# A change to a kernel

A Trainium2 kernel in Tile for eight cores. Each change is traced through the code before it is run; then its result is given, and at the end why.

## The inputs

From the reference program:

~~~python
kernel_name = 'mk_hybrid_d1_jaxref_r4_7e269e'
~~~

The reference program's inputs, by name, type and shape, before any split over the cores:

~~~text
L0_attn_a_x: bfloat16 [2, 2048, 256]
L0_attn_a_W_attn: bfloat16 [256, 768]
L0_attn_a_W_proj: bfloat16 [256, 256]
L0_attn_b_Wq: bfloat16 [256, 256]
L0_attn_b_bq: bfloat16 [256]
L0_attn_b_Wk: bfloat16 [256, 256]
L0_attn_b_bk: bfloat16 [256]
L0_attn_b_Wv: bfloat16 [256, 256]
L0_attn_b_bv: bfloat16 [256]
L0_attn_b_Wo: bfloat16 [256, 256]
L0_attn_b_bo: bfloat16 [256]
L0_attn_b_gamma: bfloat16 [256]
L0_attn_b_beta: bfloat16 [256]
L0_ffn_w1: bfloat16 [1024, 256]
L0_ffn_b1: bfloat16 [1024]
L0_ffn_w2: bfloat16 [256, 1024]
L0_ffn_b2: bfloat16 [256]
~~~

## The kernel

This version passes the check below. Parts that the changes do not touch are left out, as marked.

~~~python
import numpy as np
from concourse import bass, mybir
ALU = mybir.AluOpType
ACTF = mybir.ActivationFunctionType
AX = mybir.AxisListType
BF = mybir.dt.bfloat16
F32 = mybir.dt.float32
I32 = mybir.dt.int32
ALL = [list(range(8))]
EPS = 1e-5
SAFE = 1e30
NEG = -1e30
BACKLOG = 1.2
LAG = 1
def input_shard_spec():
    every = ("core_a", "core_b", "hbm")
    group = ("core_b", "hbm")
    return {
        "L0_attn_b_Wq": (None, group),
        "L0_attn_b_Wk": (None, group),
        "L0_attn_b_Wv": (None, group),
        "L0_attn_b_bq": (group,),
# ... lines 23 to 27 left out
def _decay_table():
    nums = np.linspace(0.0, 1.0, 512 - 16 + 1, dtype=np.float32)
    vals = 1.0 - np.power(nums, np.float32(1.0 / np.e))
    vals = np.concatenate([np.ones(15, np.float32), vals]).astype(np.float32)
    dist = np.arange(640)[None, :] - np.arange(128)[:, None]
    return np.where(dist >= 0, vals[np.clip(dist, 0, 511)], 0.0)
def _bf16(a):
    import ml_dtypes
    return np.ascontiguousarray(a.astype(ml_dtypes.bfloat16))
class Layer:
    pass
def kernel(tc, ins, outs):
    nc = tc.nc
    out = outs[0]
    x = ins["L0_attn_a_x"]
    key = np.arange(128)[:, None]
    qry = np.arange(128)[None, :]
    d_decay = nc.inline_tensor(_bf16(_decay_table()), name="c_decay")
    consts = np.concatenate(
# ... lines 47 to 55 left out
    d_consts = nc.inline_tensor(_bf16(consts), name="c_masks")
    pads = np.isin(np.arange(128) % 32, (16, 17)).astype(np.float32)[:, None]
    d_padk = nc.inline_tensor(pads, name="c_padk")
    with (
        tc.sbuf_pool(name="const", bufs=1) as cp,
        tc.sbuf_pool(name="big", bufs=1) as bp,
        tc.sbuf_pool(name="work", bufs=3) as wp,
        tc.sbuf_pool(name="probs", bufs=6) as pp,
        tc.psum_pool(name="ps_s", bufs=3) as ps_s,
        tc.psum_pool(name="ps_acc", bufs=1) as ps_acc,
        tc.psum_pool(name="ps_m", bufs=1) as ps_m,
    ):
        free_s = [True]
        mbank = ps_m.tile([128, 2, 256], F32, name="mbank")
        turn = [0]
        def mtile(shape, dt, name):
            if free_s[0]:
                return ps_s.tile(shape, dt, name=name, tag="s")
            turn[0] ^= 1
            a = mbank[0 : shape[0], turn[0], :]
            if dt is BF:
                a = a.bitcast(BF)
            a = a[:, 0 : int(np.prod(shape[1:]))]
            if len(shape) == 2:
                return a
            names = "abc"[: len(shape) - 1]
            return a.rearrange(
                f"p ({' '.join(names)}) -> p {' '.join(names)}",
                **{k: v for k, v in zip(names, shape[1:])},
            )
        pid = nc.sync.partition_id()
        x_own = cp.tile([128, 4, 256], BF, name="x_own")
# ... lines 88 to 93 left out
        for b in range(2):
            nc.sync.dma_start(
                out=x_own[64 * b : 64 * b + 64, 0, :], in_=xsrc[b][:, 0, :]
            )
        cst = cp.tile([128, 640], BF, name="cst")
        nc.scalar.dma_start(out=cst[:], in_=d_consts[:, :])
        decay2 = cp.tile([128, 512], BF, name="decay2")
# ... lines 101 to 103 left out
        padk = cp.tile([128, 1], F32, name="padk")
        nc.scalar.dma_start(out=padk[:], in_=d_padk[:, :])
        A, B = Layer(), Layer()
        A.name, B.name = "A", "B"
        grp = pid % 4
        A.wc = cp.tile([128, 2, 3, 64], BF, name="wcA")
# ... lines 110 to 114 left out
        for b in range(2):
            nc.sync.dma_start(
                out=x_own[64 * b : 64 * b + 64, 1:4, :], in_=xsrc[b][:, 1:4, :]
            )
        decay = cp.tile([128, 640], BF, name="decay")
# ... lines 120 to 122 left out
        w1s = cp.tile([128, 256], BF, name="w1s")
        nc.sync.dma_start(out=w1s[:], in_=ins["L0_ffn_w1"][:, :])
        w2s = cp.tile([128, 256], BF, name="w2s")
# ... lines 126 to 130 left out
        mhalf = cp.tile([128, 4], F32, name="mhalf")
        onesden = cp.tile([128, 32], BF, name="onesden")
        ones = cp.tile([128, 128], BF, name="ones")
        chk = cp.tile([128, 8], F32, name="chk")
        brow = cp.tile([128, 1536], BF, name="brow")
        yt = cp.tile([128, 16, 32], BF, name="yt")
        for L in (A, B):
            L.wqk = cp.tile([128, 2, 2, 4, 32], BF, name="wqk" + L.name)
            L.bias = cp.tile([128, 2], F32, name="bias" + L.name)
            L.qT = bp.tile([128, 2048], BF, name="qT" + L.name)
            L.kT = bp.tile([128, 2048], BF, name="kT" + L.name)
            L.v = bp.tile([128, 16, 4, 32], BF, name="v" + L.name)
            L.wo = cp.tile([128, 4, 256], BF, name="wo" + L.name)
        def cleared():
            nc.vector.memset(mhalf[:], -0.5)
            nc.gpsimd.memset(brow[:], 0.0)
            nc.gpsimd.memset(A.wo[:], 0.0)
            nc.gpsimd.memset(B.wo[:], 0.0)
            nc.vector.memset(A.wqk[:], 0.0)
            nc.vector.memset(onesden[:, 0:16], 0.0)
            nc.vector.memset(onesden[:, 16:32], 1.0)
            nc.vector.memset(A.bias[:, 0:1], 0.0)
            nc.vector.memset(A.v[:], 0.0)
            nc.vector.memset(ones[:], 1.0)
            nc.vector.memset(B.wqk[:], 0.0)
            nc.vector.memset(B.v[:], 1.0)
            nc.vector.memset(yt[:], 0.0)
        def padded_weights(L):
            for s in range(2):
                nc.vector.tensor_copy(
                    L.wqk[:, :, s, :, 0:16],
                    L.wc[:, :, s, :].rearrange("p a (h i) -> p a h i", h=4),
                )
        def stats_of(xs):
            n = len(xs)
            st = wp.tile([128, 4, 6], F32, name="st", bufs=4)
            mv = wp.tile([128, 4, 2], F32, name="mv", bufs=4)
            for i, v in enumerate(xs):
                nc.vector.bn_stats(st[:, i, :], v)
                nc.vector.bn_aggr(mv[:, i, :], st[:, i, :])
            r = wp.tile([128, 4], F32, name="rstd", bufs=4)
            ve = wp.tile([128, 4], F32, name="vareps", bufs=4)
            nc.vector.tensor_scalar(ve[:, 0:n], mv[:, 0:n, 1], EPS, None, op0=ALU.add)
            nc.gpsimd.tensor_tensor(r[:, 0:n], ve[:, 0:n], mhalf[:, 0:n], op=ALU.pow)
            return mv, r
        def normed(v, mv, r, i, dt=BF):
            z = wp.tile([128, 256], dt, name="z" + ("" if dt is BF else "f"))
            nc.vector.tensor_scalar(
                z[:], v, mv[:, i, 0:1], r[:, i : i + 1], op0=ALU.subtract, op1=ALU.mult
            )
            return z
        def transposed(zs):
            pt = mtile([128, len(zs), 2, 128], BF, "pt")
            for i, z in enumerate(zs):
                for a in range(2):
                    nc.tensor.transpose(pt[:, i, a, :], z[:, a * 128 : a * 128 + 128], ident)
            return pt
        def pause(t):
            if not free_s[0]:
                yield t
        def packed(zs, pt, evac=None):
            zv = zs.rearrange("p (b g) a t -> p b g a t", b=2)
            for b in range(2):
                src = pt[:, :, 64 * b : 64 * b + 64]
                if evac == "act" or b == 1 and evac == "both":
                    nc.scalar.copy(zv[:, b, 0], src)
                else:
                    nc.vector.tensor_copy(zv[:, b, 0], src)
            for b in range(2):
                (nc.gpsimd if evac == "act" else nc.vector).tensor_copy(
                    zv[:, b, 1:4].rearrange("p g a t -> p g (a t)"),
                    zv[:, b, 0:1]
                    .rearrange("p g a t -> p g (a t)")
                    .broadcast_to([128, 3, 128]),
                )
        def send_z(xs, tag):
            n = len(xs)
            mv, r = stats_of(xs)
            zs = bp.tile([128, n, 8, 2, 64], BF, name="zs" + tag, tag=f"zs{n}{tag[0]}")
            zr = bp.tile([128, n, 2, 8, 64], BF, name="zr" + tag, tag=f"zr{n}{tag[0]}")
            yield 0.45 * n + 0.9
            z = [normed(v, mv, r, i) for i, v in enumerate(xs)]
            yield 0.35 * n + 0.2
            for i in range(n):
                yield (
                    lambda: transposed([z[i]]),
                    lambda pt: packed(zs[:, i], pt[:, 0]),
                )
            with tc.collective(replica_groups=ALL, shared_outs=[zr[:]], sems=1) as cc:
                inc = 0
                for i in range(n):
                    inc += cc.remote_dma_broadcast_einops(
                        zr[:, i],
                        zs[:, i],
                        remote_sem=cc.sems[0],
                        rearrange="R p S a t -> S p a R t",
                    )
                cc.wait_inc(cc.sems[0], inc, acquire=[zr[:]])
            return zr
        def qkv(L, zr, i, j, first=False):
            w = 512 if first else 256
            def product(s, o):
                ps = mtile([128, w], F32, "psqk")
                for a in range(2):
                    nc.tensor.matmul(
                        ps[:],
                        lhsT=L.wqk[:, a, s].rearrange("p h i -> p (h i)"),
                        rhs=zr[:, i, a, o // 64 : (o + w) // 64],
                        start=a == 0,
                        stop=a == 1,
                    )
                return ps
            def biased(s, o, ps):
                d = (L.qT, L.kT)[s][:, j * 512 + o : j * 512 + o + w]
                if s == 0 and (first or L is A and j < 3):
                    nc.scalar.activation(
                        d, ps[:], ACTF.Identity, bias=L.bias[:, s : s + 1], scale=1.0
                    )
                else:
                    nc.vector.tensor_scalar(d, ps[:], L.bias[:, s : s + 1], None, op0=ALU.add)
            def values():
                pv = mtile([128, 4, 64], F32, "psv")
                for t in range(4):
                    for a in range(2):
                        nc.tensor.matmul(
                            pv[:, t, :],
                            lhsT=zr[:, i, a, 2 * t : 2 * t + 2, :].rearrange("p r t -> p (r t)"),
                            rhs=L.wc[:, a, 2, :],
                            start=a == 0,
                            stop=a == 1,
                        )
                return pv
            def kept(pv):
                o = L.v[:, 4 * j : 4 * j + 4, :, 0:16]
                src = pv[:].rearrange("p t (h i) -> p t h i", h=4)
                if L is A:
                    nc.vector.tensor_copy(o, src)
                else:
                    nc.vector.tensor_tensor(
                        o,
                        src,
                        bv_bc[:]
                        .rearrange("p (o h i) -> p o h i", o=1, h=4)
                        .broadcast_to([128, 4, 4, 16]),
                        op=ALU.add,
                    )
            for o in range(0, 512, w):
                for s in range(2):
                    yield lambda: product(s, o), lambda ps: biased(s, o, ps)
            yield values, kept
        def finish(acc, y, chk):
            T = wp.tile([128, 16, 32], F32, name="T", bufs=2)
            nc.vector.transpose(T[:].rearrange("p c i -> p (c i)"), acc)
            rec = wp.tile([128, 16], F32, name="rec")
            nc.vector.reciprocal(rec[:], T[:, :, 16])
            nc.vector.tensor_tensor(
                yt[:, :, 0:16],
                T[:, :, 0:16],
                rec[:].rearrange("p (c o) -> p c o", o=1).broadcast_to([128, 16, 16]),
                op=ALU.mult,
            )
            nc.vector.transpose(y[:], yt[:].rearrange("p c i -> p (c i)"))
            both = wp.tile([128, 16], F32, name="both")
            nc.vector.scalar_tensor_tensor(
                both[:], T[:, :, 16], 1.0, rec[:], op0=ALU.mult, op1=ALU.add, accum_out=chk
            )
        class Chunk:
            def __init__(self, L, qc, chk):
                self.L, self.qc, self.chk = L, qc, chk
                self.y = bp.tile([128, 512], BF, name=f"y{L.name}{qc}")
                d = 4 * qc
                tiles = [[k] for k in range(d)] + [[d], [d + 1, d + 3], [d + 2]]
                heavy = [t for t in tiles if t[0] >= d - 4 * (L is A)]
                light = [t for t in tiles if t not in heavy]
                order = sorted(
# ... lines 306 to 308 left out
                self.units = [Unit(self, t) for _, t in order]
                self.units[0].first = self.units[-1].last = True
                assert self.units[0].segs[0].off == 0
        class Seg:
            pass
        class Unit:
            def __init__(self, c, kts):
                self.c, self.segs, self.w = c, [], 0
                self.first = self.last = False
                q0 = 4 * c.qc
                for kt in kts:
# ... lines 320 to 324 left out
                    g.band, g.o = 0, 0
                    if c.L is A and kt >= q0 - 4:
                        g.o = 0 if g.diag else (q0 - kt) * 128
                        g.band = g.w if g.diag else min(512, 640 - g.o)
                    self.w += g.w
                    self.segs.append(g)
                self.diag = self.segs[0].diag
                self.band = sum(g.band for g in self.segs)
                self.S, self.P, self.PD = [None, None], [None, None], [None, None]
            def scores(self):
                L, c = self.c.L, self.c
                for p in range(2):
                    self.S[p] = ps_s.tile([128, 2, 512], F32, name="S", tag="s")
                for g in self.segs:
                    for h in range(4):
                        nc.tensor.matmul(
                            self.S[h // 2][:, h % 2, g.pos : g.pos + g.w],
                            lhsT=L.kT[32 * h : 32 * h + 32, g.kt * 128 : g.kt * 128 + 128],
                            rhs=L.qT[32 * h : 32 * h + 32, c.qc * 512 + g.off : c.qc * 512 + 512],
                            start=True,
                            stop=not (g.diag and L is A),
                        )
                    if g.diag and L is A:
                        for h in range(4):
                            nc.tensor.matmul(
                                self.S[h // 2][:, h % 2, g.pos : g.pos + 128],
                                lhsT=ident,
                                rhs=neg_kq,
                                start=False,
                                stop=True,
                            )
            def exp(self, p):
                w, n = self.w, self.band
                now[0] += 0.07 + w * 2 * 0.82e-3
                P = self.P[p] = pp.tile([128, 2, 512], BF, name="P")
                nc.scalar.activation(P[:, :, 0:w], self.S[p][:, :, 0:w], ACTF.Exp, scale=0.25)
                if self.diag and self.c.L is B:
                    busy(0.07 + 0.14 * len(self.segs))
                    for g in self.segs:
                        m = P[:, :, g.pos : g.pos + 128]
                        nc.vector.tensor_tensor(m, m, tri2, op=ALU.mult)
                if n:
                    busy(0.05 + n * 2 * 0.55e-3)
                    PD = self.PD[p] = pp.tile([128, 2, 512], BF, name="PD")
                    t = decay2 if len(self.segs) == 2 else decay[:, self.segs[0].o :]
                    nc.vector.tensor_tensor(
                        PD[:, :, 0:n],
                        P[:, :, 0:n],
                        t[:, 0:n].rearrange("p (o q) -> p o q", o=1).broadcast_to([128, 2, n]),
                        op=ALU.mult,
                    )
            def weigh(self):
                L, c = self.c.L, self.c
                if self.first:
                    c.acc = ps_acc.tile([128, 512], F32, name="acc", tag="acc")
                for g in self.segs:
                    last = self.last and g is self.segs[-1]
                    for h in range(4):
                        nc.tensor.matmul(
                            c.acc[32 * h : 32 * h + 32, g.off : 512],
                            lhsT=onesden[:] if L is A else L.v[:, g.kt, h, :],
                            rhs=self.P[h // 2][:, h % 2, g.pos : g.pos + g.w],
                            start=self.first,
                            stop=last and not g.band,
                            skip_group_check=True,
                        )
                    if g.band:
                        for h in range(4):
                            nc.tensor.matmul(
                                c.acc[32 * h : 32 * h + 32, g.off : g.off + g.band],
                                lhsT=L.v[:, g.kt, h, :],
                                rhs=self.PD[h // 2][:, h % 2, g.pos : g.pos + g.band],
                                start=False,
                                stop=last,
                                skip_group_check=True,
                            )
                if self.last:
                    busy(2.1)
                    finish(c.acc[:], c.y, c.chk)
        def shift_by_max(L, qc):
            for t in range(4):
                q0 = qc * 512 + t * 128
                M = wp.tile([128, 4, 32], BF, name="M", bufs=1)
                nc.vector.memset(M[:], 0.0)
                for h in range(4):
                    nb = q0 // 512 + 1
                    mx = wp.tile([128, 4], F32, name="mx", bufs=1)
                    for kb in range(nb):
                        w = min(512, q0 + 128 - kb * 512)
                        S = mtile([128, 512], F32, "Sm")
# ... lines 415 to 421 left out
                        T = wp.tile([128, 512], F32, name="Tm", bufs=1)
# ... lines 423 to 433 left out
                    m = wp.tile([128, 1], F32, name="m1", bufs=1)
# ... lines 435 to 452 left out
        def redo(c):
            L = c.L
            shift_by_max(L, c.qc)
            acc = wp.tile([128, 512], F32, name="acc_redo", bufs=1)
            nc.vector.memset(acc[:], 0.0)
            for u in [g for u in c.units for g in u.segs]:
                w, kt = u.w, u.kt
                P = wp.tile([128, 4, 512], BF, name="P_redo", bufs=1)
                for h in range(4):
                    S = mtile([128, 512], F32, "S_redo")
# ... lines 463 to 484 left out
                if u.band:
                    n = u.band
                    PD = wp.tile([128, 4, 512], BF, name="PD_redo", bufs=1)
# ... lines 488 to 507 left out
            c2 = wp.tile([128, 1], F32, name="c2", bufs=1)
            finish(acc[:], c.y, c2[:])
        def send_y(chunks, tag):
            n = len(chunks)
            yr = bp.tile([128, 8, n, 64], BF, name="yr" + tag, tag=f"yr{n}")
            with tc.collective(replica_groups=ALL, shared_outs=[yr[:]], sems=1) as cc:
                inc = 0
                for i, c in enumerate(chunks):
# ... lines 516 to 520 left out
                    )
                cc.wait_inc(cc.sems[0], inc, acquire=[yr[:]])
            return yr
        def project(L, yr, i):
# ... lines 525 to 546 left out
        def hidden(z_t, R0, n, bias):
            ph = mtile([128, n, 128], F32, "ph")
            for q in range(n):
                R = R0 + q
# ... lines 551 to 567 left out
        def front(L, chunks, hp, tag, last=False):
# ... lines 569 to 572 left out
            for i, c in enumerate(chunks):
                c.xa = bp.tile([128, 256], F32, name=f"xa_{c.qc}", tag=f"xa_{c.qc}")
# ... lines 575 to 584 left out
                else:
                    t = wp.tile([128, 256], F32, name="yo")
# ... lines 587 to 592 left out
                u = wp.tile([128, 256], F32, name="yn")
# ... lines 594 to 603 left out
            zt = wp.tile([128, 2, 2, 128], BF, name="zt", bufs=2)
# ... lines 605 to 616 left out
            for i in range(n):
                for R in range(0, 8, 2):
                    yield (
                        lambda: hidden(zt[:, i], R, 2, False),
                        lambda ph: nc.vector.tensor_tensor(
# ... lines 622 to 625 left out
                            .broadcast_to([128, 2, 128]),
                            op=ALU.add,
                        ),
                    )
        def gelu(hp, n, tag):
            yield from pause(0.5)
            hT = bp.tile([128, n, 8, 128], BF, name="hT" + tag, tag=f"hT{n}")
            nc.scalar.activation(
                hT[:].rearrange("p n r t -> p (n r t)"),
                hp.rearrange("p n r t -> p (n r t)"),
                ACTF.Gelu,
            )
            now[0] += 2.56 + 0.85 * n
            return hT
        def back(chunks, outs_, hT):
            def product(i):
                po = mtile([128, 256], F32, "po")
                nc.tensor.matmul(
                    po[:], lhsT=ones[:], rhs=brow[:, 1024:1280], start=True, stop=False
                )
                for R in range(8):
                    nc.tensor.matmul(
                        po[:],
                        lhsT=hT[:, i, R, :],
                        rhs=wT[:, :, 256 + 32 * R : 256 + 32 * R + 32],
                        start=False,
                        stop=R == 7,
                    )
                return po
            for i, c in enumerate(chunks):
                yield (
                    lambda: product(i),
                    lambda po: nc.vector.tensor_tensor(outs_[i], c.xa[:], po[:], op=ALU.add),
                )
        def hidden_rows(n, tag):
            return bp.tile([128, n, 8, 128], BF, name="hp" + tag, tag=f"hp{n}")
        def end_a(chunks, hp, tag, last=False):
            for c in chunks:
                c.x2 = bp.tile([128, 256], F32, name=f"x2_{c.qc}", tag=f"x2_{c.qc}")
                c.x2b = bp.tile([128, 256], F32, name=f"x2b_{c.qc}", tag=f"x2b_{c.qc}")
            hT = hp if last else (yield from gelu(hp, len(chunks), "A" + tag))
            yield from back(chunks, [c.x2[:] for c in chunks], hT)
            zr = yield from send_z([c.x2[:] for c in chunks], "B" + tag)
            for c in chunks:
                nc.gpsimd.tensor_tensor(c.x2b[:], c.x2[:], bet[:], op=ALU.add)
            yield from pause(1.7 + 0.75 * len(chunks))
            while not have_b:
                yield 0.5
            for i, c in enumerate(chunks):
                yield from qkv(B, zr, i, c.qc)
                ready.add(c.qc)
        def end_b(chunks, hp, tag, flags=False, last=False):
            n = len(chunks)
            w = 258 if flags else 256
            x4 = bp.tile([128, n, w], BF, name="x4" + tag, tag=f"x4{n}")
            og = bp.tile([128, 8, n, w], BF, name="og" + tag, tag=f"og{n}")
            if flags:
                ok = wp.tile([128, 8], BF, name="ok", bufs=1)
                nc.vector.tensor_scalar(ok[:], chk[:], SAFE, None, op0=ALU.is_lt)
                with nc.allow_low_precision("counts up to eight"):
                    nc.vector.tensor_reduce(
                        x4[:, 0, 256:257], ok[:], axis=AX.X, op=ALU.add
                    )
                nc.vector.memset(x4[:, 0, 257:258], 0.0)
            hT = hp if last else (yield from gelu(hp, n, "B" + tag))
            yield from back(chunks, [x4[:, i, 0:256] for i in range(n)], hT)
            yield from pause(0.5)
            with tc.collective(replica_groups=ALL, shared_outs=[og[:]], sems=1) as cc:
                inc = 0
                for i in range(n):
                    inc += cc.remote_dma_broadcast_einops(
                        og[:, :, i], x4[:, i, :], remote_sem=cc.sems[0], repeat="R p f -> S p R f"
                    )
                cc.wait_inc(cc.sems[0], inc, acquire=[og[:]])
            for i, c in enumerate(chunks):
                j = c.qc
                for b in range(2):
                    eng = nc.scalar if free_s[0] and b == 1 else nc.sync
                    eng.dma_start(
                        out=out[b, j * 512 : j * 512 + 512, :].rearrange(
# ... lines 706 to 708 left out
                    )
            return og
        def signs(w, tag):
            lt = wp.tile([128, 256], BF, name="lt" + tag, bufs=1)
            nc.vector.tensor_scalar(lt[:], w[:], 0.0, None, op0=ALU.is_lt)
            sg = wp.tile([128, 256], BF, name="sg" + tag, bufs=1)
            nc.vector.scalar_tensor_tensor(
                sg[:], w[:], 0.0, lt[:], op0=ALU.is_gt, op1=ALU.subtract
            )
            return sg
        def abs_sum(w, tag):
            al = wp.tile([128, 1], F32, name="al" + tag, bufs=1)
            nc.vector.tensor_reduce(
                al[:], w[:], axis=AX.X, op=ALU.add, apply_absolute_value=True
            )
            return al
        def run(gen):
            while True:
                try:
                    got = next(gen)
                    if isinstance(got, tuple):
                        got[1](got[0]())
                except StopIteration as e:
                    return e.value
        ENG = {
            mybir.EngineType.PE,
            mybir.EngineType.Activation,
            mybir.EngineType.DVE,
        }
        zrA = [
            bp.tile([128, 1, 2, 8, 64], BF, name=f"zrA{j}", tag=f"zrA{j}") for j in range(4)
        ]
        def early(j, mv, r, i, evac):
            z = normed(x_own[:, j, :], mv, r, i)
            pt = transposed([z])
            zs = bp.tile([128, 1, 8, 2, 64], BF, name=f"zsA{j}", tag=f"zsA{j}")
            packed(zs[:, 0], pt[:, 0], evac)
            return zs
        def exchanged(js, zss):
            with tc.collective(
                replica_groups=ALL, shared_outs=[zrA[j][:] for j in js], sems=1
            ) as cc:
                inc = 0
                for j, zs in zip(js, zss):
                    inc += cc.remote_dma_broadcast_einops(
                        zrA[j][:, 0],
                        zs[:, 0],
                        remote_sem=cc.sems[0],
                        rearrange="R p S a t -> S p a R t",
                    )
                cc.wait_inc(cc.sems[0], inc, acquire=[zrA[j][:] for j in js])
        with tc.manual_schedule(engines=ENG):
            cleared()
            mv0, r0 = stats_of([x_own[:, 0, :]])
            nc.vector.tensor_copy(A.bias[:, 1:2], padk[:])
            padded_weights(A)
            zs0 = early(0, mv0, r0, 0, "both")
            exchanged([0], [zs0])
            mv1, r1 = stats_of([x_own[:, 1, :]])
            zs1 = early(1, mv1, r1, 0, "both")
            exchanged([1], [zs1])
            mv2, r2 = stats_of([x_own[:, j, :] for j in (2, 3)])
            first = qkv(A, zrA[0], 0, 0, first=True)
            for _ in range(2):
                fill, empty = next(first)
                empty(fill())
        for n, o, c in (
            ("L0_ffn_b1", 0, 1024),
            ("L0_ffn_b2", 1024, 256),
            ("L0_attn_b_bo", 1280, 256),
        ):
            nc.sync.dma_start(
                out=brow[0:1, o : o + c], in_=ins[n].rearrange("(o c) -> o c", o=1)
            )
        for L, n in ((A, "L0_attn_a_W_proj"), (B, "L0_attn_b_Wo")):
            w = ins[n].rearrange("(g h i) d -> h i g d", g=4, h=4)
            for h in range(4):
                nc.sync.dma_start(out=L.wo[32 * h : 32 * h + 16, :, :], in_=w[h])
        B.wc = cp.tile([128, 2, 3, 64], BF, name="wcB")
        for s, n in enumerate(("q", "k", "v")):
            nc.sync.dma_start(
                out=B.wc[:, :, s, :],
                in_=ins["L0_attn_b_W" + n].rearrange("(a p) c -> p a c", p=128),
            )
        b_small = cp.tile([128, 2], BF, name="b_small")
        for s, n in enumerate(("q", "k")):
            bv = ins["L0_attn_b_b" + n].rearrange("(h i o) -> h i o", h=4, o=1)
# ... lines 796 to 799 left out
        bv_bc = cp.tile([128, 64], BF, name="bv_bc")
        gam = cp.tile([128, 256], BF, name="gam")
        bet = cp.tile([128, 256], BF, name="bet")
# ... lines 803 to 807 left out
        wT = cp.tile([128, 8, 512], BF, name="wT")
        b1T = cp.tile([128, 8], F32, name="b1T")
        def ffn_weights():
            wsend = cp.tile([128, 512], BF, name="wsend")
            al2 = abs_sum(w2s, "2")
            parts = wp.tile([128, 4], BF, name="parts", bufs=1)
            rest = wp.tile([128, 2], F32, name="rest", bufs=1)
# ... lines 815 to 822 left out
            alpha2 = wp.tile([128, 1], F32, name="alpha2", bufs=1)
            def folded():
                ps = mtile([128, 4], F32, "ps_al")
                for k in range(3):
                    nc.tensor.matmul(
                        ps[:, 0:1],
                        lhsT=fold,
                        rhs=parts[:, k : k + 1],
                        start=k == 0,
                        stop=k == 2,
                    )
                return ps
            yield folded, lambda ps: nc.vector.tensor_copy(alpha2[:], ps[:, 0:1])
            al1 = abs_sum(w1s, "1")
            nc.vector.tensor_scalar(al1[:], al1[:], 1.0 / 256, None, op0=ALU.mult)
            s1 = signs(w1s, "1")
            nc.vector.tensor_scalar(s1[:], s1[:], al1[:, 0:1], None, op0=ALU.mult)
            yield 1.0
            yield (
                lambda: transposed([s1]),
                lambda p1: nc.vector.tensor_copy(
                    wsend[:, 0:256].rearrange("p (a c) -> p a c", a=2), p1[:, 0]
                ),
            )
            s2 = signs(w2s, "2")
            nc.vector.tensor_scalar(s2[:], s2[:], alpha2[:, 0:1], None, op0=ALU.mult)
            yield 1.0
            yield (
                lambda: transposed([s2]),
                lambda p2: nc.vector.tensor_copy(
                    wsend[:, 256:512].rearrange("p (q a d) -> p a q d", q=4, a=2),
                    p2[:, 0].rearrange("p a (q d) -> p a q d", q=4),
                ),
            )
            def biases():
                ps = mtile([128, 8], F32, "psb1")
                for R in range(8):
                    nc.tensor.matmul(
                        ps[:, R : R + 1],
                        lhsT=brow[:, R * 128 : R * 128 + 128],
                        rhs=ones[:, 0:1],
                        start=True,
                        stop=True,
                    )
                return ps
            yield biases, lambda ps: nc.vector.tensor_copy(b1T[:], ps[:])
            with tc.collective(replica_groups=ALL, shared_outs=[wT[:]], sems=1) as cc:
                inc = cc.remote_dma_broadcast_einops(
                    wT[:], wsend[:], remote_sem=cc.sems[0], repeat="R p f -> S p R f"
                )
                cc.wait_inc(cc.sems[0], inc, acquire=[wT[:]])
            yield from pause(3.0)
            have_w.append(True)
        def prepare_b():
            padded_weights(B)
            yield 0.75
            bz = cp.tile([128, 2], F32, name="bz")
            nc.vector.memset(bz[:], 0.0)
            for h in range(4):
                nc.vector.tensor_copy(
                    bz[32 * h : 32 * h + 16, :], b_small[32 * h : 32 * h + 16, :]
                )
            nc.vector.tensor_copy(B.bias[:, 0:1], bz[:, 0:1])
            nc.vector.tensor_add(B.bias[:, 1:2], bz[:, 1:2], padk[:])
            have_b.append(True)
        ready_a, ready, have_w, have_b = {0}, set(), [], []
        now = [0.0]
        vector = [0.0]
        def busy(t):
            vector[0] = max(vector[0], now[0]) + t
        def start_a():
            for j in (1, 2):
                yield from qkv(A, zrA[j], 0, j)
                ready_a.add(j)
            yield from ffn_weights()
            yield from qkv(A, zrA[3], 0, 3)
            ready_a.add(3)
            yield from prepare_b()
        ca = [Chunk(A, j, chk[:, j : j + 1]) for j in range(4)]
        cb = [Chunk(B, j, chk[:, 4 + j : 5 + j]) for j in range(4)]
        for i, c in enumerate(cb):
            c.of_a = ca[i]
        hps = {}
        def after(c):
            L, i = c.L, c.qc
            if L is A:
                if i == 0:
                    return
                cs = ca[0:2] if i == 1 else [c]
                tag = "PPQY"[i]
                hp = hidden_rows(len(cs), "A" + tag)
                yield from front(A, cs, hp[:], tag)
                yield from end_a(cs, hp[:], tag)
            elif i == 1:
                hps[B] = hidden_rows(3, "BX")
                yield from front(B, cb[0:2], hps[B][:, 0:2], "P")
                have_p.add(B)
            elif i == 2:
                yield from front(B, cb[2:3], hps[B][:, 2:3], "Q")
                while B not in have_p:
                    yield 0.5
                yield from end_b(cb[0:3], hps[B][:], "X")
            elif i == 3:
                hp = hidden_rows(1, "BY")
                yield from front(B, cb[3:4], hp[:], "Y", last=True)
                og_last.append((yield from end_b(cb[3:4], hp[:], "Y", flags=True, last=True)))
        have_p = set()
        og_last = []
        stream = [u for c in ca + cb for u in c.units]
        side, due = [[], [start_a()]], [0.0, 0.0]
        held, full = [None, None], []
        def start(k, gen):
            if not side[k]:
                due[k] = now[0]
            side[k].append(gen)
        def step(lanes=(0, 1)):
            if vector[0] > now[0] + BACKLOG:
                return
            if full:
                k, empty, ps = full.pop()
                empty(ps)
                busy(0.45)
            for k in lanes:
                while side[k] and due[k] <= now[0] and not (full and full[0][0] == k):
                    if held[k] is None:
                        try:
                            got = next(side[k][0])
                        except StopIteration:
                            side[k].pop(0)
                            continue
                        if not isinstance(got, tuple):
                            due[k] = now[0] + got
                            continue
                        held[k] = got
                    if full:
                        break
                    fill, empty = held[k]
                    held[k] = None
                    full.append((k, empty, fill()))
        def force(lanes):
            now[0] = max(now[0], vector[0] - BACKLOG)
            if not full:
                now[0] = max(now[0], min(due[k] for k in lanes if side[k]))
            step(lanes)
        def need(u):
            have = ready_a if u.c.L is A else ready
            while u.c.qc not in have:
                force([1] if u.c.L is A or u.c.qc == 2 else [0])
        with tc.manual_schedule(engines=ENG):
            n = len(stream)
            stream[0].scores()
            run(first)
            exchanged([2, 3], [early(j, mv2, r2, j - 2, "act") for j in (2, 3)])
            free_s[0] = False
            done = 0
            def weigh(k):
                u = stream[k]
                u.weigh()
                if u.last and k < n - 1:
                    start(1 if u.c in (ca[2], cb[1]) else 0, after(u.c))
            for k, u in enumerate(stream):
                u.exp(0)
                if k + 1 < n:
                    need(stream[k + 1])
                    stream[k + 1].scores()
                step()
                u.exp(1)
                while done <= k - LAG - stream[done].first:
                    weigh(done)
                    done += 1
                step()
            while done < n:
                weigh(done)
                done += 1
            while full or any(side):
                force((0, 1))
            free_s[0] = True
            run(after(cb[3]))
        ps = mtile([1, 8], F32, "pschk")
        nc.tensor.matmul(
            ps[:], lhsT=ones[:, 0:1], rhs=og_last[0][:, :, 0, 256], start=True, stop=True
        )
        cnt = wp.tile([1, 1], I32, name="cnt", bufs=1)
        nc.vector.tensor_reduce(cnt[:], ps[:], axis=AX.X, op=ALU.min)
        v = nc.values_load(
            cnt[0:1, 0:1],
            engines=(
                mybir.EngineType.PE,
                mybir.EngineType.Activation,
                mybir.EngineType.DVE,
                mybir.EngineType.Pool,
                mybir.EngineType.SP,
            ),
            min_val=0,
            max_val=1024,
        )
        with tc.If(v < 1024):
            for L, cs in ((A, ca), (B, cb)):
                for c in cs:
                    redo(c)
                    hp = hidden_rows(1, L.name + "R")
                    run(front(L, [c], hp[:], "R", last=True))
                    if L is A:
                        run(end_a([c], hp[:], "R", last=True))
                    else:
                        run(end_b([c], hp[:], "R", last=True))
~~~

## The check

Each version is built for the chip and then run in the instruction-level simulator with its race detector on. The run must end, and the outputs must be finite and agree with the reference within bounds. A version can fail by a data race, a semaphore race, a deadlock, NaN or inf, wrong values, a read of memory that it has not written, or a refusal by the build. The simulator fills memory that was never written with NaN and refuses most reads of bytes that still belong to an earlier tile. Tile gives a tile its slot at its first write; tiles of one tag take their slots in the order in which the code first writes them, while other ready work may be reordered; a deadlock over slots is found when the kernel is built.

## Change 1, to the kernel above

~~~diff
--- before.py
+++ after.py
@@ -153,7 +153,6 @@
             nc.vector.memset(A.v[:], 0.0)
             nc.vector.memset(ones[:], 1.0)
             nc.vector.memset(B.wqk[:], 0.0)
-            nc.vector.memset(B.v[:], 1.0)
             nc.vector.memset(yt[:], 0.0)
         def padded_weights(L):
             for s in range(2):
@@ -229,11 +228,12 @@
             return zr
         def qkv(L, zr, i, j, first=False):
             w = 512 if first else 256
-            def product(s, o):
-                ps = mtile([128, w], F32, "psqk")
+            def product(s, o, ps=None):
+                if ps is None:
+                    ps = mtile([128, w], F32, "psqk")
                 for a in range(2):
                     nc.tensor.matmul(
-                        ps[:],
+                        ps,
                         lhsT=L.wqk[:, a, s].rearrange("p h i -> p (h i)"),
                         rhs=zr[:, i, a, o // 64 : (o + w) // 64],
                         start=a == 0,
@@ -275,8 +275,8 @@
                         op=ALU.add,
                     )
             for o in range(0, 512, w):
-                for s in range(2):
-                    yield lambda: product(s, o), lambda ps: biased(s, o, ps)
+                for s in (1, 0) if first else (0, 1):
+                    yield lambda ps=None: product(s, o, ps), lambda ps: biased(s, o, ps)
             yield values, kept
         def finish(acc, y, chk):
             T = wp.tile([128, 16, 32], F32, name="T", bufs=2)
@@ -744,34 +744,31 @@
             zs = bp.tile([128, 1, 8, 2, 64], BF, name=f"zsA{j}", tag=f"zsA{j}")
             packed(zs[:, 0], pt[:, 0], evac)
             return zs
-        def exchanged(js, zss):
+        def sent(cc, sem, j, zs):
+            return cc.remote_dma_broadcast_einops(
+                zrA[j][:, 0], zs[:, 0], remote_sem=sem, rearrange="R p S a t -> S p a R t"
+            )
+        with tc.manual_schedule(engines=ENG | {mybir.EngineType.Pool}):
+            cleared()
             with tc.collective(
-                replica_groups=ALL, shared_outs=[zrA[j][:] for j in js], sems=1
+                replica_groups=ALL, shared_outs=[zrA[0][:], zrA[1][:]], sems=2
             ) as cc:
-                inc = 0
-                for j, zs in zip(js, zss):
-                    inc += cc.remote_dma_broadcast_einops(
-                        zrA[j][:, 0],
-                        zs[:, 0],
-                        remote_sem=cc.sems[0],
-                        rearrange="R p S a t -> S p a R t",
-                    )
-                cc.wait_inc(cc.sems[0], inc, acquire=[zrA[j][:] for j in js])
-        with tc.manual_schedule(engines=ENG):
-            cleared()
-            mv0, r0 = stats_of([x_own[:, 0, :]])
-            nc.vector.tensor_copy(A.bias[:, 1:2], padk[:])
-            padded_weights(A)
-            zs0 = early(0, mv0, r0, 0, "both")
-            exchanged([0], [zs0])
-            mv1, r1 = stats_of([x_own[:, 1, :]])
-            zs1 = early(1, mv1, r1, 0, "both")
-            exchanged([1], [zs1])
-            mv2, r2 = stats_of([x_own[:, j, :] for j in (2, 3)])
-            first = qkv(A, zrA[0], 0, 0, first=True)
-            for _ in range(2):
-                fill, empty = next(first)
-                empty(fill())
+                mv0, r0 = stats_of([x_own[:, 0, :]])
+                nc.vector.tensor_copy(A.bias[:, 1:2], padk[:])
+                padded_weights(A)
+                zs0 = early(0, mv0, r0, 0, "both")
+                inc0 = sent(cc, cc.sems[0], 0, zs0)
+                mv1, r1 = stats_of([x_own[:, 1, :]])
+                cc.wait_inc(cc.sems[0], inc0, acquire=[zrA[0][:]])
+                zs1 = early(1, mv1, r1, 0, "both")
+                inc1 = sent(cc, cc.sems[1], 1, zs1)
+                first = qkv(A, zrA[0], 0, 0, first=True)
+                for _ in range(2):
+                    fill, empty = next(first)
+                    empty(fill())
+                mv2, r2 = stats_of([x_own[:, j, :] for j in (2, 3)])
+                nc.gpsimd.memset(B.v[:], 1.0)
+                cc.wait_inc(cc.sems[1], inc1, acquire=[zrA[1][:]])
         for n, o, c in (
             ("L0_ffn_b1", 0, 1024),
             ("L0_ffn_b2", 1024, 256),
@@ -885,15 +882,17 @@
             nc.vector.tensor_copy(B.bias[:, 0:1], bz[:, 0:1])
             nc.vector.tensor_add(B.bias[:, 1:2], bz[:, 1:2], padk[:])
             have_b.append(True)
-        ready_a, ready, have_w, have_b = {0}, set(), [], []
+        ready_a, ready, have_w, have_b = {0, 1}, set(), [], []
         now = [0.0]
         vector = [0.0]
         def busy(t):
             vector[0] = max(vector[0], now[0]) + t
         def start_a():
-            for j in (1, 2):
-                yield from qkv(A, zrA[j], 0, j)
-                ready_a.add(j)
+            while turn2:
+                yield 0.1
+            yield from second
+            yield from qkv(A, zrA[2], 0, 2)
+            ready_a.add(2)
             yield from ffn_weights()
             yield from qkv(A, zrA[3], 0, 3)
             ready_a.add(3)
@@ -971,9 +970,32 @@
         with tc.manual_schedule(engines=ENG):
             n = len(stream)
             stream[0].scores()
+            free_s[0] = False
             run(first)
-            exchanged([2, 3], [early(j, mv2, r2, j - 2, "act") for j in (2, 3)])
-            free_s[0] = False
+            z23 = [normed(x_own[:, j, :], mv2, r2, j - 2) for j in (2, 3)]
+            second = qkv(A, zrA[1], 0, 1, first=True)
+            both = ps_s.tile([128, 2, 512], F32, name="psqk1", tag="s")
+            def chunk_one():
+                fill, empty = next(second)
+                empty(fill(both[:, turn2.pop(), :]))
+            turn2 = [1, 0]
+            def chunks_two_three():
+                zss = []
+                for j in (2, 3):
+                    pt = transposed([z23[j - 2]])
+                    zss.append(
+                        bp.tile([128, 1, 8, 2, 64], BF, name=f"zsA{j}", tag=f"zsA{j}")
+                    )
+                    packed(zss[-1][:, 0], pt[:, 0], "act")
+                with tc.collective(
+                    replica_groups=ALL,
+                    shared_outs=[zrA[2][:], zrA[3][:]],
+                    sems=1,
+                    stream="chunks 2 and 3",
+                ) as cc:
+                    inc = sum(sent(cc, cc.sems[0], j, zss[j - 2]) for j in (2, 3))
+                    cc.wait_inc(cc.sems[0], inc, acquire=[zrA[2][:], zrA[3][:]])
+            hooks = {(0, 0): chunk_one, (0, 1): chunk_one, (1, 1): chunks_two_three}
             done = 0
             def weigh(k):
                 u = stream[k]
@@ -982,11 +1004,13 @@
                     start(1 if u.c in (ca[2], cb[1]) else 0, after(u.c))
             for k, u in enumerate(stream):
                 u.exp(0)
+                hooks.get((k, 0), lambda: None)()
                 if k + 1 < n:
                     need(stream[k + 1])
                     stream[k + 1].scores()
                 step()
                 u.exp(1)
+                hooks.get((k, 1), lambda: None)()
                 while done <= k - LAG - stream[done].first:
                     weigh(done)
                     done += 1
~~~

### Trace

1. Hunks in order.
   - `cleared()`: loses `nc.vector.memset(B.v[:], 1.0)`.
   - `qkv.product`: takes an optional `ps`; the matmul output becomes `ps` instead of `ps[:]`.
   - The `qkv` loop: K before Q when `first`; the fill lambda gets `ps=None`.
   - Opening block: `exchanged` becomes `sent`; Pool joins the manual engines; one collective with two semaphores covers `zrA[0]` and `zrA[1]`; `B.v` is memset on GpSimd.
   - `ready_a` starts as `{0, 1}`; `start_a` waits on `turn2`, then runs `second`, then chunk 2 from `zrA[2]`.
   - Second block: `free_s[0] = False` comes before `run(first)`; adds `z23`, `second`, `both` (tag "s") and hooks at (0,0), (0,1), (1,1). The last hook sends chunks 2 and 3.
   - Main loop: calls the hooks after `exp(0)` and `exp(1)`.

2. `B.v`. Is it still filled with ones before use? `nc.gpsimd.memset(B.v[:], 1.0)` stands in the opening block, and the target is SBUF, which GpSimd can write. `kept` for B writes columns 0:16 much later, behind `have_b`. The ones in columns 16:32 therefore exist first, and Tile orders Pool against DVE on that tile.

3. `product`. In the opening block `ps` is None, so `mtile` gives a `[128, 512]` F32 tile, one bank. In `chunk_one` it is `both[:, 0, :]`, then `both[:, 1, :]`, one bank each. `biased` takes `ps[:]` of either. Whether a bare tile is accepted as the matmul output is not shown by the printed lines; no verdict rests on it. The lambdas bind `s` and `o` late, but each is called before the generator resumes.

4. K before Q in `first`. The two opening trips give s=1 (DVE, `A.bias[:, 1:2]` from `padk`) and s=0 (ScalarE, `A.bias[:, 0:1]`, memset). Both `kT` and `qT` for chunk 0 exist before `stream[0].scores()`.

5. Opening collective. `inc0` counts only on `cc.sems[0]` and `inc1` only on `cc.sems[1]`, so one exchange's increments cannot meet the other's wait. `cc.wait_inc(cc.sems[0], inc0, acquire=[zrA[0][:]])` precedes `first`, which reads `zrA[0]`. The second wait precedes any reader of `zrA[1]`, all of which sit in the second block.

6. Slots of tag "s" (three, two banks each; with acc and mbank that is 8 banks). `stream[0]` takes two and `both` takes the third at hook (0,0). `stream[1].scores()` then needs the slot of S[0], freed by `exp(0)`, and that of S[1], freed by `exp(1)` of unit 0. Could PE block that `exp(1)`? It reads S[1], written earlier, and on ScalarE it follows only `exp(0)`; the K evacuation of `chunk_one` is on DVE. The Q evacuation on ScalarE comes after `exp(1)`. No cycle appears here.

7. `ready_a = {0, 1}`. Can chunk 1 of `A.v` be weighed before `kept` writes it? Chunk 0 has units [0], [1,3], [2], so chunk 1 starts at k=3, and `done <= k - LAG - stream[done].first` weighs unit 3 at k=5. The side lane must have emitted `kept` before the first unit that reads `A.v` rows 4..7 is weighed, so its clock has to be run by hand.

8. Trip k=0. The assertion on `units[0].segs[0].off` makes the first unit [0], w=512. `exp(0)`: `now` = 0.07 + 512*2*0.82e-3 = 0.91; `vector` = 0.91 + 0.613 = 1.52. Hook (0,0) pops 0 from `turn2`, leaving `[1]`. First `step()`: 1.52 is below 0.91+1.2; lane 1 has due 0; `start_a` sees `turn2` and yields 0.1, so due is 1.01, beyond 0.91. `exp(1)`: `now` = 1.82, `vector` = 2.43. Hook (0,1) empties `turn2`. Second `step()`: due 1.01 <= 1.82, so `yield from second` gives `values, kept`; `values()` is emitted and `full` holds `kept`.

9. Trip k=1. `exp(0)` with w 512 gives `now` about 2.73 and `vector` 3.35 (with w 256, about 2.31 and 2.77). No hook is at (1,0). First `step()`: no backlog stop either way; `full.pop()` emits `kept` for chunk 1. So the question of step 7 closes: `A.v` rows 4..7 are written seven trips before their first weigh.

10. The same `step()` does not end there. `full` is now empty, due[1] is still 1.01, and `held[1]` is None, so the loop calls `next(side[1][0])` again. `second` is exhausted and `start_a` goes on to `yield from qkv(A, zrA[2], 0, 2)`. That yields the product with s=0, o=0, w=256, and the loop runs `full.append((k, empty, fill()))`. Emitted on PE: two matmuls with `rhs=zr[:, i, a, o // 64 : (o + w) // 64]`, that is `zrA[2][:, 0, a, 0:4]`.

11. Who has written `zrA[2]` by then? Its only writer is `sent(cc, cc.sems[0], j, zss[j - 2])` inside `chunks_two_three`, hooked at (1, 1). In the loop body that hook follows `step()` and `u.exp(1)` of k=1. In the version before, `exchanged([2, 3], ...)` stood ahead of the whole loop, with its `wait_inc(..., acquire=...)`. That block is removed, and with it the wait that ordered every `qkv` of chunk 2 behind the arrival. The new guard `while turn2` covers only chunk 1's K and Q.

12. Could reordering rescue it? The collective comes later in the trace than the matmuls, so Tile records a write after a read; it has no reason to move the write ahead. PE is also in the manual order. `zrA2` has its own tag with nobody writing it earlier, so the matmuls read bytes no instruction has filled.

13. Could the timing keep lane 1 idle in that step? That would need `vector` above `now` + 1.2 or due[1] above `now`. The gap of `vector` over `now` is at most about 0.61, and due is 1.01 against at least 2.31. Neither holds, so the read happens on every run.

14. Further on: at hook (1,1) `full` still holds that product, because the `step()` that would empty it comes after the hook. The mbank halves: `run(first)` values use half 1, chunk 1's values half 0, the chunk 2 product half 1, the transposes half 0 and then half 1. The last transpose overwrites the unevacuated product, so `biased` would put the wrong data into `qT` even with valid input. This is a second fault, met later.

15. `z23` and `packed(..., "act")` have their inputs: `mv2, r2` come from the opening block and `x_own` from its DMAs. The meaning of `stream="chunks 2 and 3"` is not shown and nothing is concluded from it.

16. Weighing: `both`, the hooks of chunk 1 and the early `ready_a` hold. The read of `zrA[2]` at k=1 before its exchange is fixed by build-time code and precedes the mbank overwrite. The forecast is a refused read of memory that was never written.

Verdict before the run: it reads memory that it has not written, or goes out of bounds (chance of passing: 4 in 100).

### Result

The version read memory that it had not written, or went out of bounds.

~~~text
concourse.bass_interp.WorkerFailure: Worker process crashed during simulation: 1 (exit code 1), 2 (exit code 1), 3 (exit code 1), 4 (exit code 1), 5 (exit code 1), 6 (exit code 1), 7 (exit code 1), 8 (exit code 1)
Worker 1 raised RuntimeError: Attempt to read data for sbuf tensor zrA2_162 (id: 34) accessed memory that's uninitialized
(The other workers' errors are in this exception's `raised`, and on stderr.)
~~~

## Trying a fix

Steps 10 and 11 of the trace found this: the message's `zrA2` is `zrA[2]`, read by chunk 2's first product at k=1 before the hook at (1, 1). Step 14's overwritten mbank half comes from the same missing guard. The chunk 2 lane must wait for that hook.

~~~diff
--- before.py
+++ after.py
@@ -892,4 +892,6 @@
                 yield 0.1
             yield from second
+            while (1, 1) in hooks:
+                yield 0.1
             yield from qkv(A, zrA[2], 0, 2)
             ready_a.add(2)
@@ -1011,5 +1013,5 @@
                 step()
                 u.exp(1)
-                hooks.get((k, 1), lambda: None)()
+                hooks.pop((k, 1), lambda: None)()
                 while done <= k - LAG - stream[done].first:
                     weigh(done)
~~~

At k=1 the first `step()` empties chunk 1's `kept`, then the lane yields 0.1 with `full` empty. The hook's transposes can take both mbank halves safely, and its `wait_inc` precedes every read of `zrA[2]` and `zrA[3]`. Chunk 2 starts in the next `step()`, long before `need` asks for it. No tile or count is added. The remaining risk is a hidden race in the two collectives, whose stream handling is not printed. Chance of passing: 77 in 100.

The patched version passed the check.

The run confirms that chunk 2's lane has to wait for the hook at (1, 1); the patched version was not run on a chip. The patch cures the fault: the first product on `zrA[2]` is now traced after its exchange. It gives up that product's earlier place in the trace and keeps the whole change. The `pop` ends the wait, so the two hunks work together; neither was run alone.

## Why change 1 failed

The rule comes from the message: as here, an ordinary matmul's read of SBUF bytes that nothing has written is refused. `wait_inc` merely declares a count; its `acquire=` orders this core's later reads, and here the read is earlier. In the starting kernel `exchanged([2, 3], ...)` stood before the loop.

By the code, a chip would get the first 256 columns of chunk 2's `qT` wrong, from stale bytes and, in half of them, from the transpose of step 14, and no printed line recomputes them: harm (not run).

The trace in hindsight. The forecast of the trace was right. Steps 10 and 11 decided it, after step 8 ran the side lane's clock. Step 9 has two slips of rounding: with w 256 it gives `vector` as "2.77", but 2.43 + 0.05 + 256*2*0.55e-3 is 2.76, and with w 512 it gives "3.35", but 2.73 + 0.613 is 3.34; the backlog test is unaffected. Which unit stands at k=1 depends on the left-out sort, and step 9 tried both widths. The result bears out step 12: reordering did not rescue the read. Step 14's second fault was never reached: the patched version lacks it, since lane 1 yields until (1, 1) has run, so `full` is empty when the transposes take the `mbank` halves. The overwrite it describes is partial: the last `transposed` call fills 256 bf16 columns, which cover the first 128 of the product's 256 float32 columns, and that is enough to spoil `qT`. Step 3's doubt about a bare tile as `ps` is settled by the patched version's pass.

To carry over. When an exchange moves from before a scheduling loop into a hook inside it, run the side generator's clock by hand and check that its guard covers the last hook it depends on, not just the first ones.
